# A change to a kernel

A Trainium2 kernel in Tile. Each change is traced through the code before it is run; then its result is given, and at the end why.

## The inputs

The reference program's inputs, by name, type and shape:

~~~text
x: float32 [4, 384, 32, 32]
L0_conv_x_proj_weight: float32 [4, 44, 384]
L0_conv_dt_projs_weight: float32 [4, 384, 12]
L0_conv_dt_projs_bias: float32 [4, 384]
L0_conv_A_logs: float32 [1536, 16]
L0_conv_Ds: float32 [1536]
L0_conv_ln_weight: float32 [384]
L0_conv_ln_bias: float32 [384]
L1_attn_qkv_w: float32 [384, 1152]
L1_attn_qkv_b: float32 [1152]
L1_attn_proj_w: float32 [384, 384]
L1_attn_proj_b: float32 [384]
L1_attn_gate: float32 [384]
L1_ffn_gate_w: float32 [384, 4]
L1_ffn_gate_b: float32 [4]
L1_ffn_w1: float32 [4, 384, 1536]
L1_ffn_b1: float32 [4, 1536]
L1_ffn_w2: float32 [4, 1536, 384]
L1_ffn_b2: float32 [4, 384]
~~~

## The kernel

This version passes the check below. Parts that the changes do not touch are left out, as marked.

~~~python
from contextlib import ExitStack
import numpy as np
import concourse.bass as bass
import concourse.tile as tile
from concourse import mybir
from concourse.bass import ts
from concourse.masks import make_identity
from concourse._compat import with_exitstack
F32 = mybir.dt.float32
AF = mybir.ActivationFunctionType
ALU = mybir.AluOpType
AX = mybir.AxisListType
PSUM = bass.MemoryType.PSUM
P = 128
B, D, HH, WW = 4, 384, 32, 32
L = HH * WW
T = D // P
HB = 512
NH = L // HB
KG, NS, R = 4, 16, 12
XR = R + 2 * NS
GROUPS = 32
GC = D // GROUPS
HEADS, HD, WIN = 6, 64, 64
JB = P // 32
NB = T * JB
SG = 4
NG = NS // SG
LQ = L // 4
KW = WIN + P
NE, HID = 4, 4 * D
CH = 384
NCH, HT = HID // CH, CH // P
MB = 2 * L // P + NE - 1
NT = L // P
NROW, NHS, NWT = 11, 4, 8
EARLY, LATER = -6.0, 6.0
LEAD = 0.6
HID_RANK = 2
GELU_BIAS = EARLY
FAVOUR = 1.0
CORES = 1
NEG = -1.0e30
def bcast(ap, n):
    return ap.unsqueeze(1).to_broadcast([ap.shape[0], n, ap.shape[1]])
def bcast_last(ap, n):
    return ap.unsqueeze(2).to_broadcast([ap.shape[0], ap.shape[1], n])
def flat(ap):
    return ap.rearrange("p a b -> p (a b)")
def colmajor(ap):
    return ap.rearrange("p (h w) -> p w h", w=WW)
class Stock:
    def __init__(self, m, pool, tag, n, shape):
        self.m, self.free = m, []
        self.tags, self.queue = {}, []
        self.add(pool, tag, n, shape)
    def add(self, pool, tag, n, shape):
        self.free += [(pool, f"{tag}{i}", shape, 0.0) for i in range(n)]
    def now(self, name):
        pool, tag, shape, t = self.free.pop(0)
        ap = pool.tile(shape, F32, tag=tag, name=name)
        self.tags[id(ap)] = pool, tag, shape, ap
        self.m.written[ap.tensor.name] = t, None
        return ap
    def take(self, name, rank=1, n=1):
        me = [n, rank]
        self.queue.append(me)
        self.queue.sort(key=lambda q: q[1])
        yield lambda: len(self.free) >= n and (n > 1 or self.first() is me)
        self.queue.remove(me)
        got = [self.now(name) for _ in range(n)]
        return got if n > 1 else got[0]
    def first(self):
        return next(me for me in self.queue if me[0] == 1)
    def give(self, *tiles):
        for ap in tiles:
            pool, tag, shape, ap = self.tags.pop(id(ap))
            name = ap.tensor.name
            t = max(self.m.written.pop(name)[0], self.m.read.pop(name, (0.0, None))[0])
            self.free.append((pool, tag, shape, t))
class Op:
    def __init__(self, eng, outs, ins, cost, table, size):
        self.eng, self.outs, self.ins, self.cost, self.table, self.size = eng, outs, ins, cost, table, size
        self.work = 0.0
TABLES = {AF.Exp: "exp", AF.Ln: "ln", AF.Gelu: "gelu", AF.Sqrt: "sqrt"}
TABLE_LOAD = 1.3
class Calls(list):
    def __getattr__(self, op):
        return lambda *a, **k: self.append((op, a, k))
class Engine:
    def __init__(self, m, name, real):
        self.m, self.name, self.real = m, name, real
    def __getattr__(self, op):
        return lambda *a, **k: self.run(op, a, k)
    def run(self, op, a, k):
        yield self.ask(op, a, k)
        return getattr(self.real, op)(*a, **k)
    def all(self, calls):
        asked = [self.ask(*c) for c in calls]
        outs, ins = ([ap for o in asked for ap in getattr(o, side)] for side in ("outs", "ins"))
        whole = Op(self.name, outs, ins, sum(o.cost for o in asked), None, 0)
        whole.work = sum(o.work for o in asked)
        yield whole
        for op, a, k in calls:
            getattr(self.real, op)(*a, **k)
    def ask(self, op, a, k):
# ... lines 107 to 127 left out
        elif self.name == "pe":
            cost = max(n, 90) * (0.00088 if op == "transpose" else 0.00176)
            if outs[0].shape[0] == 32:
                cost *= 0.51
            if ins[0].shape[0] < 32:
                cost *= 0.6
        elif self.name == "act":
            cost = 0.08 + 0.00085 * n + 0.1 * sum(hasattr(k.get(v), "tensor") for v in ("bias", "scale"))
# ... lines 136 to 141 left out
        else:
            cost = 0.17 + 0.00198 * n if "scan" in op else 0.14 + 0.00105 * n
            if n < 256 and not any(v.space == PSUM for v in outs + ins):
                cost += 0.5
        asked = Op(self.name, outs, ins, cost, table, size)
        if self.name == "pe":
            asked.work = cost * min(ins[0].shape[0], P) / P if outs[0].shape[0] > 32 else 0.5 * cost
        return asked
def _nbytes(ap):
    n = 4
    for s in ap.shape:
        n *= s
    return n
HOP = 0.15
DMA_RATE, DMA_TIME = 0.38e6, 2.2
class Machine:
    def __init__(self, nc):
        self.clock = dict(pe=0.0, act=0.0, dve=0.0, pool=0.0, sp=0.0)
        self.busy = dict(self.clock)
        self.written, self.read = {}, {}
        self.dram, self.worked = {}, {}
        self.dma, self.table, self.t, self.reach = 0.0, None, 0.0, 0.0
        self.pending = {e: [] for e in self.clock}
        self.waiting = []
        self.pe, self.act, self.dve = Engine(self, "pe", nc.tensor), Engine(self, "act", nc.scalar), Engine(self, "dve", nc.vector)
        self.pool, self.sp = Engine(self, "pool", nc.gpsimd), Engine(self, "sp", nc.sync)
    def span(self, ap):
        lo = ap.offset
        if not isinstance(lo, int):
            return 0, 1 << 60
        return lo, lo + sum(s * (n - 1) for s, n in ap.ap) + 1
    def ready(self, op):
        t = 0.0
        for ap in op.ins:
            t = max(t, self.when(ap, op.eng, False))
        for ap in op.outs:
            t = max(t, self.when(ap, op.eng, True))
        return t
    def margin(self, op, bias):
        return MARGIN if bias and op.eng in QUEUES else 0.0
    def when(self, ap, eng, write):
        name = ap.tensor.name
        if name in self.dram:
            lo, hi = self.span(ap)
            return max([t for l, h, t, w in self.dram[name] if l < hi and lo < h and (w or write)], default=0.0)
        t, e = self.written.get(name, (0.0, None))
        t += HOP if e != eng else 0.0
        if write:
            r, e = self.read.get(name, (0.0, None))
            t = max(t, r + (HOP if e != eng else 0.0))
        return t
    def settled(self, *tiles):
        names = [ap.tensor.name for ap in tiles]
        return lambda: max(self.written.get(n, (0.0, None))[0] for n in names) <= self.t + SOON
    def account(self, op, start):
# ... lines 197 to 201 left out
        if e == "pe":
            left, end = op.cost, start
            while left > 0:
                n = int(end / WINDOW)
                f = 1.0 if self.worked.get(n - 1, 0.0) > WINDOW / 3 else COLD
                step = min(left * f, (n + 1) * WINDOW - end + 1e-6)
                self.worked[n] = self.worked.get(n, 0.0) + op.work * step / f / op.cost
                left, end = left - step / f, end + step
# ... lines 210 to 222 left out
        self.reach = max(self.reach, end)
    def spawn(self, gen, bias=0.0, done=None):
        self.step(gen, bias, done)
    def step(self, gen, bias, done):
        while True:
            try:
# ... lines 229 to 236 left out
            if not r():
                self.waiting.append((r, gen, bias, done))
                return
    def together(self, gens, most, bias=0.0):
        gens, state = list(gens), dict(active=0)
        def ended():
            state["active"] -= 1
        while gens or state["active"]:
            while gens and state["active"] < most:
                state["active"] += 1
                self.spawn(gens.pop(0), bias, ended)
            yield lambda: state["active"] < (most if gens else 1)
    def choose(self, eng):
        c, now = self.pending[eng], self.clock[eng]
        t0 = max(now, min(p[0] for p in c))
        able = [p for p in c if p[0] <= t0 + 0.05]
        if eng == "act":
            same = [p for p in able if p[2].table in (None, self.table)]
            late = [p for p in able if p[2].table not in (None, self.table) and t0 - p[0] > PATIENCE]
            able = late or same or able
        best = min(able, key=lambda p: p[0] + p[1])
        return t0, best
    def run(self):
        while True:
# ... lines 261 to 274 left out
            if best is None:
                if not self.waiting or self.t > self.reach:
                    break
                self.t += 0.5
# ... lines 279 to 290 left out
PATIENCE = 3.0
SOON = 0.5
WINDOW, COLD = 3.413, 1.9
MARGIN, QUEUES = 1.0, ("sp",)
# ... lines 295 to 302 left out
):
    nc = tc.nc
    const = ctx.enter_context(tc.tile_pool(name="const", bufs=1))
    dram = ctx.enter_context(tc.tile_pool(name="dram", bufs=2, space=bass.MemoryType.DRAM))
    def const_load(src, shape, name):
        dst = const.tile(shape, F32, name=name)
        nc.sync.dma_start(dst, src)
        return dst
# ... lines 311 to 313 left out
    lnw_sb = const_load(lnw, [P, T], "lnw_sb")
    lnb_sb = const_load(lnb, [P, T], "lnb_sb")
# ... lines 316 to 322 left out
    ident = const.tile([P, P], F32, name="ident")
    make_identity(nc, ident)
    eps = const.tile([P, 1], F32, name="eps")
    nc.vector.memset(eps, 1e-5)
    dsum = const.tile([P, T], F32, name="dsum")
    nc.vector.tensor_reduce(dsum, ds_sb.rearrange("p k t -> p t k"), AX.X, ALU.add)
    fold = const.tile([P, 32], F32, name="fold")
    nc.vector.tensor_reduce(fold, ident.rearrange("p (d s) -> p d s", s=SG), AX.X, ALU.add)
    gm = const.tile([P, T, GROUPS], F32, name="gm")
# ... lines 332 to 340 left out
    gt_sb = const.tile([GROUPS, D], F32, name="gt_sb")
# ... lines 342 to 350 left out
    mask = const.tile([P, KW], F32, name="mask")
# ... lines 352 to 360 left out
    ones = const.tile([P, P], F32, name="ones")
    nc.vector.memset(ones, 1.0)
    before = const.tile([P, P], F32, name="before")
    nc.gpsimd.memset(before, 1.0)
    nc.gpsimd.affine_select(
        before, before, pattern=[[1, P]], compare_op=ALU.is_gt, fill=0.0,
        base=0, channel_multiplier=-1,
    )
    count = const.tile([P, MB], F32, name="count")
    count_p = const.tile([P, NT], F32, name="count_p")
    a4 = const.tile([P, KG, T, JB, NG], F32, name="a4")
    m = Machine(nc)
    ps_a = ctx.enter_context(tc.tile_pool(name="ps_a", bufs=1, space=PSUM))
    ps_b = ctx.enter_context(tc.tile_pool(name="ps_b", bufs=1, space=PSUM))
    das_ = Stock(m, ps_a, "dA", 2, [P, L])
    banks = Stock(m, ps_b, "ps", 3, [P, HB])
    ybank = Stock(m, ps_b, "yf", 1, [P, HB])
    with tc.tile_pool(name="setup", bufs=1) as setup:
        count_i = setup.tile([P, MB], mybir.dt.int32, name="count_i")
# ... lines 380 to 382 left out
        al_sb = setup.tile([P, KG, T, NS], F32, name="al_sb")
        nc.sync.dma_start(al_sb, alog)
        sel = setup.tile([P, JB, P], F32, name="sel_j")
# ... lines 386 to 391 left out
        own = setup.tile([P, SG], F32, name="own")
        nc.vector.tensor_reduce(own, ident.rearrange("p (d s) -> p s d", s=SG), AX.X, ALU.add)
        for j in range(JB):
# ... lines 395 to 399 left out
            am = setup.tile([P, KG * T * NG, SG], F32, tag="am", name="am")
# ... lines 401 to 409 left out
    work = ctx.enter_context(tc.tile_pool(name="work", bufs=1))
    rp = ctx.enter_context(tc.tile_pool(name="rp", bufs=2))
    zs_ = Stock(m, work, "z", 7, [P, L])
    dtus, dts = (Stock(m, work, n, 2, [P, L]) for n in ("dtu", "dts"))
    bs_, cs_ = (Stock(m, work, n, 4, [P, L]) for n in ("rb", "rc"))
    rows = Stock(m, work, "row", NROW, [P, D])
    xbs, xbts, hss, ybs = (
        Stock(m, work, tag, n, [P, D]) for tag, n in (("xb", 1), ("xbt", 2), ("hs", NHS), ("yb", 1))
    )
    srows = Stock(m, work, "sr", 4 * CORES, [P, D])
    us_all = Stock(m, work, "u", 2, [P, L])
    keys = Stock(m, work, "key", 2, [P, T * KW])
    yps = Stock(m, work, "yp", 3, [P, LQ])
    pts_ = Stock(m, work, "pt", 3, [P, 4 * P])
    wts = Stock(m, work, "wt", NWT, [P, T * CH])
    sts = Stock(m, rp, "st", 4, [P, 6 * NH])
    bbs_ = Stock(m, rp, "bb", 3, [P, HID // P])
    udr = [dram.tile([T, P, L], F32, tag="udr", name="udr") for _ in range(B)]
    xdr = [dram.tile([KG, XR, L], F32, tag="xdr", name="xdr") for _ in range(B)]
    ydr = [dram.tile([T, JB, P, LQ], F32, tag="ydr", name="ydr") for _ in range(B)]
    t1dr = [dram.tile([P, T, L], F32, tag="t1dr", name="t1dr") for _ in range(B)]
    t2dr = [dram.tile([P, T, L], F32, tag="t2dr", name="t2dr") for _ in range(B)]
    tkdr = [dram.tile([NT, P, D], F32, tag="tkdr", name="tkdr") for _ in range(B)]
    xsdr = [dram.tile([MB * P, D], F32, name="xsdr", tag=f"xs{n}", bufs=1) for n in range(2)]
    ysdr = [dram.tile([MB * P, D], F32, tag="ysdr", name="ysdr") for _ in range(B)]
    wl1 = dram.tile([NE, NCH, P, T * CH], F32, name="wl1", bufs=1)
    wl2 = dram.tile([NE, NCH, P, HT * D], F32, name="wl2", bufs=1)
    pwl = dram.tile([P, T * D], F32, name="pwl", bufs=1)
    ORDER = (1, 3, 0, 2)
    turns = [(b, ORDER[ki]) for b in range(B) for ki in range(KG)]
    blocks = [(i, t, j) for i in range(len(turns)) for t in range(T) for j in range(JB)]
    NSLOT = len(blocks) * NG
    TS, IS = JB * NG, NB * NG
    AHEAD = 3
    xds, dtws, bcs, dtrs, spreads = {}, {}, {}, {}, {}
    zs, das, ready = {}, {}, set()
    have = set()
    count_of = dict(scan=0, times=0)
    pe, act, dve, pool, sp = m.pe, m.act, m.dve, m.pool, m.sp
    def scans(n):
        return lambda: count_of["scan"] >= n
    def copy(dst, src):
        if on_vector():
            yield from dve.tensor_copy(dst, src)
        else:
            yield from act.copy(dst, src)
    def on_vector():
        lead = FAVOUR if count_of["scan"] < NSLOT else 0.1
        return m.clock["dve"] + lead < m.clock["act"]
# ... lines 459 to 461 left out
        wv = w.rearrange("p (t o) -> p t o", t=T)
# ... lines 463 to 465 left out
        ps = yield from banks.take("ps_pb")
        mm = Calls()
# ... lines 468 to 499 left out
    def group_norm(b):
        yield scans(max(b * KG * IS - 80, 0))
        us_ = us_all if b else zs_
        mv = rp.tile([P, T, 2], F32, tag="mv", name="mv", bufs=1)
        def moments(t):
            u = yield from us_.take("xn")
            yield from sp.dma_start(u, x[b, ts(t, P)].rearrange("p h w -> p (h w)"))
            st = yield from sts.take("st")
            for h in range(NH):
                yield from dve.bn_stats(st[:, 6 * h : 6 * h + 6], u[:, ts(h, HB)])
            yield from dve.bn_aggr(mv[:, t, :], st)
            us_.give(u)
            sts.give(st)
        yield from m.together([moments(t) for t in range(T)], T if b == 0 else 1, EARLY)
        g = rp.tile([P, 5, T], F32, tag="g", name="g", bufs=1)
        mean, g_mean, dev, g_rstd, g_off = (g[:, n, :] for n in range(5))
        yield from dve.tensor_copy(mean, mv[:, :, 0])
        gs = rp.tile([GROUPS, 2], F32, tag="gs", name="gs")
        ps = yield from banks.take("ps_gm", 0)
        for n, src in enumerate((mean, dev)):
# ... lines 520 to 529 left out
            if src is mean:
                yield from dve.tensor_copy(g_mean, ps[:, :T])
                yield from dve.tensor_tensor(dev, mean, g_mean, ALU.subtract)
                yield from dve.tensor_tensor(dev, dev, dev, ALU.mult)
                yield from dve.tensor_tensor(dev, dev, mv[:, :, 1], ALU.add)
        yield from act.activation(g_rstd, ps[:, :T], AF.Sqrt, bias=eps)
        banks.give(ps)
        yield from dve.reciprocal(g_rstd, g_rstd)
        yield from dve.scalar_tensor_tensor(g_off, g_mean, -1.0, g_rstd, ALU.mult, ALU.mult)
        def normal(t):
            u = yield from us_.take("un")
            yield from sp.dma_start(u, x[b, ts(t, P)].rearrange("p h w -> p (h w)"))
            yield from act.activation(
                u, u, AF.Identity, bias=g_off[:, t : t + 1], scale=g_rstd[:, t : t + 1]
            )
            yield from sp.dma_start(udr[b][t], u)
            yd = yield from zs_.take("yd")
            yield from act.activation(yd, u, AF.Copy, scale=dsum[:, t : t + 1])
            us_.give(u)
            for j in range(JB):
                yield from sp.dma_start(
                    ydr[b][t, j].rearrange("(q d) l -> d q l", q=4),
                    yd[32 * j : 32 * j + 32, :].rearrange("d (q l) -> d q l", q=4),
                )
            zs_.give(yd)
        yield from m.together([normal(t) for t in range(T)], T if b == 0 else 1, EARLY)
        have.add(("u", b))
        def project(pair):
            xos = yield from zs_.take("xo", n=2)
            for h in range(NH):
# ... lines 560 to 583 left out
        yield from m.together([project(pair) for pair in (0, 1)], 2 if b == 0 else 1, EARLY)
    def turn_loads():
        for i, (b, k) in enumerate(turns):
            yield lambda: ("x", b, k) in have and (i == 0 or (i - 1, T - 1) in dtrs)
            xd = work.tile([32 + R, HB], F32, tag="xd", name="xd")
            dtw_sb = work.tile([32 + R, D], F32, tag="dtw", name="dtw_sb")
            for h in range(NH):
                r = slice(32 * h, 32 * h + R)
                yield from sp.dma_start(xd[r], xdr[b][k, :R, ts(h, HB)])
                yield from sp.dma_start(dtw_sb[r], dtw[:, k])
            xds[i], dtws[i] = xd, dtw_sb
    def state_rows(c):
        for i, (b, k) in enumerate(turns):
            for g in range(NG):
                yield lambda: ("x", b, k) in have
                bc = yield from (cs_ if c else bs_).take("bc")
                r = R + c * NS + SG * g
                yield from sp.dma_start(
                    bc, xdr[b][k, r : r + SG, :].unsqueeze(0).to_broadcast([32, SG, L])
                )
                bcs[i, g, c] = bc
    def time_steps():
        for i, (b, k) in enumerate(turns):
            for t in range(T):
# ... lines 608 to 610 left out
                e = work.tile([P, L], F32, tag="e", name="e")
                dt = work.tile([P, L], F32, tag="dt", name="dt")
# ... lines 613 to 652 left out
                dtr = dram.tile([2, P, L], F32, tag="dtr", name="dtr", bufs=4)
# ... lines 654 to 656 left out
    def spread(c):
        for n, (i, t, j) in enumerate(blocks):
            yield lambda: (i, t) in dtrs
            dst = yield from (dtus if c else dts).take("dts")
            yield from sp.dma_start(
                dst, dtrs[i, t][c, 32 * j : 32 * j + 32, :].unsqueeze(1).to_broadcast([32, SG, L])
            )
            spreads[n, c] = dst
    def times_b():
        for s in range(NSLOT):
            n, g = divmod(s, NG)
            i = blocks[n][0]
            yield lambda: (
                (n, 1) in spreads and (i, g, 0) in bcs and s <= count_of["scan"] + AHEAD
            )
            z = yield from zs_.take("z", 0)
            yield from pool.tensor_tensor(z, spreads[n, 1], bcs[i, g, 0], ALU.mult)
            zs[s] = z
            count_of["times"] += 1
            if g == NG - 1:
                dtus.give(spreads.pop((n, 1)))
            if n % NB == NB - 1:
                bs_.give(bcs.pop((i, g, 0)))
    def decay():
        for s in range(NSLOT):
            n, g = divmod(s, NG)
            i, t, j = blocks[n]
            yield lambda: (n, 0) in spreads
            da = yield from das_.take("dA")
            yield from act.activation(
                da, spreads[n, 0], AF.Exp, scale=a4[:, turns[i][1], t, j, g : g + 1]
            )
            das[s] = da
            if g == NG - 1:
                dts.give(spreads.pop((n, 0)))
    def times_c(s, h, on_pool):
        n, g = divmod(s, NG)
        i = blocks[n][0]
        yield lambda: (i, g, 1) in bcs
        if on_pool:
            yield from pool.tensor_tensor(zs[s], zs[s], bcs[i, g, 1], ALU.mult)
        else:
            yield from dve.tensor_tensor(zs[s], h, bcs[i, g, 1], ALU.mult)
            das_.give(h)
        if n % NB == NB - 1:
            cs_.give(bcs.pop((i, g, 1)))
        ready.add(s)
    def scan():
        for s in range(NSLOT):
            n, g = divmod(s, NG)
            i = blocks[n][0]
            yield lambda: s in zs and s in das
            z, da = zs[s], das.pop(s)
            on_pool = count_of["times"] >= min(s + AHEAD, NSLOT) and m.clock["pool"] < m.clock["dve"] + LEAD
            h = z if on_pool else da
            if turns[i][1] >= 2:
                yield from dve.tensor_tensor_scan(
                    h[:, ::-1], da[:, ::-1], z[:, ::-1], 0.0, ALU.mult, ALU.add
                )
            else:
                yield from dve.tensor_tensor_scan(h, da, z, 0.0, ALU.mult, ALU.add)
            count_of["scan"] = s + 1
            if g == 0:
                m.spawn(fold_y(n), EARLY)
            if on_pool:
                das_.give(da)
                m.spawn(times_c(s, h, True))
            else:
                yield from times_c(s, h, False)
        ended.append(True)
        yield lambda: len(das_.free) == 2
        for stock in (banks, ybank):
            stock.free.append(das_.free.pop(0))
    ended = []
    def fold_y(n):
        i, t, j = blocks[n]
        b, k = turns[i]
        prev = yield from yps.take("yp")
        yield from sp.dma_start(prev, ydr[b][t, j])
        ps = None
        for g in range(NG):
            yield lambda: n * NG + g in ready
            z = zs[n * NG + g]
            yield m.settled(z)
            mm = Calls()
            if ps is None:
                ps = yield from banks.take("ps_y", 0)
                y = ps[:, :LQ]
                mm.matmul(y, ident, prev, start=True, stop=False)
            for q in range(4):
                if k % 2:
                    rhs = z.rearrange("p (w h) -> p h w", h=HH)[:, ts(q, HH // 4), :]
                else:
                    rhs = z[:, ts(q, LQ)]
                mm.matmul(y[32 * q : 32 * q + 32, :], fold, rhs, start=False, stop=g == NG - 1)
            yield from pe.all(mm)
            zs_.give(zs.pop(n * NG + g))
        yield from act.copy(prev, y)
        banks.give(ps)
        yield from sp.dma_start(ydr[b][t, j], prev)
        yps.give(prev)
        folded[b] = folded.get(b, 0) + 1
        if folded[b] == KG * NB:
            have.add(("scan", b))
    folded = {}
    def three(name, src):
        yield m.settled(src)
        ps = yield from banks.take(name)
        mm = Calls()
        for t in range(T):
            mm.transpose(ps[:, ts(t, P)], src[:, ts(t, P)], ident)
        yield from pe.all(mm)
        return ps
    def stats(mv, a, src):
        st = yield from sts.take("st6")
        yield from dve.bn_stats(st[:, :6], src)
        yield from dve.bn_aggr(mv[:, a, :], st[:, :6])
        sts.give(st)
    def deviation(mv, n):
        rs = rp.tile([P, NT], F32, tag=f"rs{n}", name="rs")
        nm = rp.tile([P, NT], F32, tag=f"nm{n}", name="nm")
        ps = yield from banks.take("ps_rs")
        v = ps[:, :NT]
        yield from act.activation(v, mv[:, :, 1], AF.Sqrt, bias=eps)
        yield from dve.reciprocal(v, v)
        yield from dve.scalar_tensor_tensor(nm, mv[:, :, 0], -1.0, v, ALU.mult, ALU.mult)
        yield from act.copy(rs, v)
        banks.give(ps)
        return rs, nm
    def tokens(name, src, a):
        dst = yield from rows.take(name)
        yield from sp.dma_start(
            dst[:, :D].rearrange("p (t l) -> p t l", t=T), src[:, :, ts(a, P)]
        )
        return dst
    def front(b):
        mv0 = rp.tile([P, NT, 2], F32, tag="mv0", name="mv0")
        mv1 = rp.tile([P, NT, 2], F32, tag="mv1", name="mv1")
        def load_y(a):
            dst = yield from rows.take("yl")
            q, r = divmod(a, NT // 4)
            for t in range(T):
                yield from sp.dma_start(
                    dst[:, ts(t, P)], ydr[b][t, :, 32 * q : 32 * q + 32, ts(r, P)]
                )
            return dst
        def first(a):
            yl = yield from load_y(a)
            ps = yield from three("ps_y0", yl)
            rows.give(yl)
            yield from stats(mv0, a, ps[:, :D])
            banks.give(ps)
        def second(a):
            yl = yield from load_y(a)
            xr = yield from rows.take("xr")
            yn = yield from rows.take("yn")
            yield from sp.dma_start(
                xr[:, :D].rearrange("p (t l) -> p t l", t=T),
                x[b].rearrange("(t p) h w -> p t (h w)", p=P)[:, :, ts(a, P)],
            )
            ps = yield from three("ps_y1", yl)
            rows.give(yl)
            yield from act.activation(
                yn[:, :D], ps[:, :D], AF.Identity, bias=nm0[:, a : a + 1], scale=rs0[:, a : a + 1]
            )
            banks.give(ps)
            g = yield from three("ps_g", yn)
            rows.give(yn)
            for t in range(T):
                yield from act.activation(
                    g[:, ts(t, P)], g[:, ts(t, P)], AF.Gelu,
                    bias=lnb_sb[:, t : t + 1], scale=lnw_sb[:, t : t + 1],
                )
            yield from dve.tensor_tensor(xr[:, :D], g[:, :D], xr[:, :D], ALU.add)
            banks.give(g)
            yield from sp.dma_start(
                t1dr[b][:, :, ts(a, P)], xr[:, :D].rearrange("p (t l) -> p t l", t=T)
            )
            ps = yield from three("ps_t", xr)
            rows.give(xr)
            yield from stats(mv1, a, ps[:, :D])
            banks.give(ps)
        yield from m.together([first(a) for a in range(NT)], 4, EARLY)
        rs0, nm0 = yield from deviation(mv0, 0)
        yield from m.together([second(a) for a in range(NT)], 4, EARLY)
        dev1[b] = yield from deviation(mv1, 1)
    dev1, dev2 = {}, {}
    def attention(b):
        mv2 = rp.tile([P, NT, 2], F32, tag="mv2", name="mv2")
        rs, nm = dev1[b]
        kts, vts, core, scored = {}, {}, [], set()
        scale = 1.0 / float(np.sqrt(HD))
        def weights(name, src):
            w = yield from wts.take(name)
            yield from sp.dma_start(w.rearrange("p (t o) -> p t o", t=T), src)
            return w
        qkv = qkvw.rearrange("(t p) o -> p t o", p=P)
        wq = yield from weights("wq", qkv[:, :, :D])
        wk = yield from weights("wk", qkv[:, :, D : 2 * D])
        wv = yield from weights("wv", qkv[:, :, 2 * D :])
        wp = yield from weights("wp", pwl.rearrange("p (t o) -> p t o", t=T))
        def attend(a):
            tt = yield from tokens("tt", t1dr[b], a)
            xn = yield from rows.take("xn")
            ps = yield from three("ps_t1", tt)
            yield from act.activation(
                xn[:, :D], ps[:, :D], AF.Identity, bias=nm[:, a : a + 1], scale=rs[:, a : a + 1]
            )
            banks.give(ps)
            xt = yield from rows.take("xt")
            ps = yield from three("ps_x1", xn)
            rows.give(xn)
            yield from copy(xt[:, :D], ps[:, :D])
            banks.give(ps)
            q = yield from rows.take("q")
# ... lines 872 to 919 left out
            mx = rp.tile([P, 2, HEADS], F32, tag="mx", name="mx")
            sums = rp.tile([P, HEADS], F32, tag="sums", name="sums")
# ... lines 922 to 1029 left out
            )
            ps = yield from three("ps_t2", tt)
            rows.give(tt)
            yield from stats(mv2, a, ps[:, :D])
            banks.give(ps)
            if a == NT - 1:
                keys.give(kts.pop(a))
                rows.give(vts.pop(a))
        yield from m.together([attend(a) for a in range(NT)], 3, EARLY)
        wts.give(wq, wk, wv, wp)
        dev2[b] = yield from deviation(mv2, 2)
    routed = {}
    def route(b):
        rs, nm = dev2[b]
        p = rp.tile([P, NT, NE], F32, tag="p", name="p")
        def logits(a):
            t2 = yield from tokens("t2", t2dr[b], a)
            tk = yield from rows.take("tk")
            ps = yield from three("ps_t3", t2)
            rows.give(t2)
            yield from act.activation(
                tk[:, :D], ps[:, :D], AF.Identity, bias=nm[:, a : a + 1], scale=rs[:, a : a + 1]
            )
            banks.give(ps)
            yield from sp.dma_start(tkdr[b][a], tk[:, :D])
            xt = yield from rows.take("xlt")
            ps = yield from three("ps_xt", tk)
            rows.give(tk)
            yield from copy(xt[:, :D], ps[:, :D])
            mm = Calls()
            for t in range(T):
                mm.matmul(
                    ps[:, D : D + NE], xt[:, ts(t, P)], gw_sb[:, t, :], start=t == 0, stop=t == T - 1
                )
            yield from pe.all(mm)
            rows.give(xt)
            yield from dve.tensor_tensor(p[:, a, :], ps[:, D : D + NE], gb_sb, ALU.add)
            banks.give(ps)
        yield from m.together([logits(a) for a in range(NT)], 4, EARLY)
        ps = yield from banks.take("ps_r")
        at = [0]
        def part(*shape):
            n = int(np.prod(shape))
            v = ps[:, at[0] : at[0] + n]
            at[0] += n
            return v.rearrange("p (a b) -> p a b", a=shape[0]) if len(shape) == 2 else v
# ... lines 1076 to 1080 left out
        r = rp.tile([P, NT], F32, tag="r", name="r")
# ... lines 1082 to 1099 left out
        sel = rp.tile([P, NT, NE], F32, tag="sel", name="sel2", bufs=1)
# ... lines 1101 to 1107 left out
        accs = rp.tile([P, NT + 1, NE], F32, tag="acc", name="acc", bufs=1)
# ... lines 1109 to 1112 left out
        mm = Calls()
# ... lines 1114 to 1117 left out
        nb = rp.tile([P, NE], F32, tag="nb", name="nb")
# ... lines 1119 to 1126 left out
        slot = rp.tile([P, NT, NE], F32, tag="slot", name="slot", bufs=1)
# ... lines 1128 to 1130 left out
        eid = rp.tile([P, MB], mybir.dt.int32, tag="eid", name="eid")
# ... lines 1132 to 1136 left out
        place = rp.tile([P, 2, NT], F32, tag="place", name="place", bufs=1)
        gate = rp.tile([P, 2, NT], F32, tag="gate", name="gate")
        idx = rp.tile([P, 2, NT], mybir.dt.uint32, tag="idx", name="idx")
# ... lines 1140 to 1149 left out
        def scatter(a):
            tk = yield from rows.take("tks")
            yield from sp.dma_start(tk, tkdr[b][a])
            for n in range(2):
                yield from pool.indirect_dma_start(
                    out=xs, out_offset=bass.IndirectOffsetOnAxis(ap=idx[:, n, a : a + 1], axis=0),
                    in_=tk, in_offset=None,
                )
            rows.give(tk)
        yield from m.together([scatter(a) for a in range(NT)], 4, EARLY)
        routed[b] = xs, idx, p, eid, gate
    def experts(b):
        xs, idx, p, eid, gate = routed[b]
        es, bbs, xts, w1s, w2s, hids = {}, {}, {}, {}, {}, {}
        NP = NCH // 2
        left = []
        def turn_in(o, xb):
            xt = yield from xbts.take("xbt")
            ps = yield from three("ps_xb", xb)
            yield from copy(xt[:, :D], ps[:, :D])
            banks.give(ps)
            xts[o] = xt
            xbs.give(xb)
# ... lines 1173 to 1209 left out
        def gelus(o, c, ps, hs):
            for j in range(HT):
                jj = c * HT + j
                yield from act.activation(
                    hs[:, ts(j, P)], ps[:, ts(j, P)], AF.Gelu, bias=bbs[o][:, jj : jj + 1]
                )
            banks.give(ps)
            hids[o, c] = hs
            if c == NCH - 1:
                bbs_.give(bbs.pop(o))
# ... lines 1220 to 1235 left out
        def leave(o, y):
            yb = yield from ybs.take("yb")
            yield from copy(yb[:, :D], y[:, :D])
            ybank.give(y)
            yield from sp.dma_start(ysdr[b][ts(o, P), :], yb[:, :D])
            ybs.give(yb)
            left.append(o)
# ... lines 1243 to 1279 left out
        yield from m.together([one(a) for a in range(NT)], 2, LATER)
        have.add(("out", b))
    def layer1():
        for b in range(B):
            yield lambda: ("scan", b) in have
            for f in (front, attention, route):
                yield lambda: f is not route or b < 2 or ("out", b - 2) in have
                yield from f(b)
    def mixture():
        for b in range(B):
            yield lambda: b in routed
            yield from experts(b)
            m.spawn(combine(b), LATER)
# ... lines 1293 to 1303 left out
def _channels(a):
    a = a.reshape(*a.shape[:-1], T, P)
    return np.moveaxis(a, -1, 0)
def kernel(**inputs):
# ... lines 1308 to 1335 left out
    for name, v in feeds.items():
        v = np.ascontiguousarray(v)
        arrays[f"in_{name}_dram"] = v
        args.append(
            nc.dram_tensor(
# ... lines 1341 to 1343 left out
    args.append(nc.dram_tensor("out_0_dram", (B, D, HH, WW), F32, kind="ExternalOutput").ap())
# ... lines 1345 to 1349 left out
~~~

## The check

Each version is built for the chip and then run in the instruction-level simulator with its race detector on. The run must end, and the outputs must be finite and agree with the reference within bounds. A version can fail by a data race, a semaphore race, a deadlock, NaN or inf, wrong values, a read of memory that it has not written, or a refusal by the build. The simulator fills memory that was never written with NaN and refuses most reads of bytes that still belong to an earlier tile. Tile gives a tile its slot at its first write; tiles of one tag take their slots in the order in which the code first writes them, while other ready work may be reordered; a deadlock over slots is found when the kernel is built.

## Change 1, to the kernel above

~~~diff
--- before.py
+++ after.py
@@ -26,19 +26,20 @@
 NB = T * JB
 SG = 4
 NG = NS // SG
-LQ = L // 4
+LH = L // 2
 KW = WIN + P
 NE, HID = 4, 4 * D
 CH = 384
 NCH, HT = HID // CH, CH // P
 MB = 2 * L // P + NE - 1
 NT = L // P
-NROW, NHS, NWT = 11, 4, 8
+NROW, NHS, NWT = 10, 4, 8
 EARLY, LATER = -6.0, 6.0
 LEAD = 0.6
 HID_RANK = 2
 GELU_BIAS = EARLY
 FAVOUR = 1.0
+TILES, EPS = 3, 1e-5
 CORES = 1
 NEG = -1.0e30
 def bcast(ap, n):
@@ -82,6 +83,7 @@
     def __init__(self, eng, outs, ins, cost, table, size):
         self.eng, self.outs, self.ins, self.cost, self.table, self.size = eng, outs, ins, cost, table, size
         self.work = 0.0
+        self.steady = False
 TABLES = {AF.Exp: "exp", AF.Ln: "ln", AF.Gelu: "gelu", AF.Sqrt: "sqrt"}
 TABLE_LOAD = 1.3
 class Calls(list):
@@ -100,6 +102,7 @@
         outs, ins = ([ap for o in asked for ap in getattr(o, side)] for side in ("outs", "ins"))
         whole = Op(self.name, outs, ins, sum(o.cost for o in asked), None, 0)
         whole.work = sum(o.work for o in asked)
+        whole.steady = asked[-1].steady
         yield whole
         for op, a, k in calls:
             getattr(self.real, op)(*a, **k)
@@ -128,7 +131,7 @@
         elif self.name == "pe":
             cost = max(n, 90) * (0.00088 if op == "transpose" else 0.00176)
             if outs[0].shape[0] == 32:
-                cost *= 0.51
+                cost = 0.108 + 0.000417 * n
             if ins[0].shape[0] < 32:
                 cost *= 0.6
         elif self.name == "act":
@@ -145,6 +148,7 @@
                 cost += 0.5
         asked = Op(self.name, outs, ins, cost, table, size)
         if self.name == "pe":
+            asked.steady = outs[0].shape[0] == 32
             asked.work = cost * min(ins[0].shape[0], P) / P if outs[0].shape[0] > 32 else 0.5 * cost
         return asked
 def _nbytes(ap):
@@ -203,7 +207,7 @@
             left, end = op.cost, start
             while left > 0:
                 n = int(end / WINDOW)
-                f = 1.0 if self.worked.get(n - 1, 0.0) > WINDOW / 3 else COLD
+                f = 1.0 if op.steady or self.worked.get(n - 1, 0.0) > WINDOW / 3 else COLD
                 step = min(left * f, (n + 1) * WINDOW - end + 1e-6)
                 self.worked[n] = self.worked.get(n, 0.0) + op.work * step / f / op.cost
                 left, end = left - step / f, end + step
@@ -324,6 +328,8 @@
     make_identity(nc, ident)
     eps = const.tile([P, 1], F32, name="eps")
     nc.vector.memset(eps, 1e-5)
+    half = const.tile([P, 1], F32, name="half")
+    nc.vector.memset(half, -0.5)
     dsum = const.tile([P, T], F32, name="dsum")
     nc.vector.tensor_reduce(dsum, ds_sb.rearrange("p k t -> p t k"), AX.X, ALU.add)
     fold = const.tile([P, 32], F32, name="fold")
@@ -410,7 +416,7 @@
     work = ctx.enter_context(tc.tile_pool(name="work", bufs=1))
     rp = ctx.enter_context(tc.tile_pool(name="rp", bufs=2))
     zs_ = Stock(m, work, "z", 7, [P, L])
-    dtus, dts = (Stock(m, work, n, 2, [P, L]) for n in ("dtu", "dts"))
+    dtus, dts = (Stock(m, work, n, 4, [P, L]) for n in ("dtu", "dts"))
     bs_, cs_ = (Stock(m, work, n, 4, [P, L]) for n in ("rb", "rc"))
     rows = Stock(m, work, "row", NROW, [P, D])
     xbs, xbts, hss, ybs = (
@@ -419,15 +425,15 @@
     srows = Stock(m, work, "sr", 4 * CORES, [P, D])
     us_all = Stock(m, work, "u", 2, [P, L])
     keys = Stock(m, work, "key", 2, [P, T * KW])
-    yps = Stock(m, work, "yp", 3, [P, LQ])
+    yps = Stock(m, work, "yp", 2, [P, LH])
     pts_ = Stock(m, work, "pt", 3, [P, 4 * P])
     wts = Stock(m, work, "wt", NWT, [P, T * CH])
     sts = Stock(m, rp, "st", 4, [P, 6 * NH])
+    rns = Stock(m, rp, "rn", 6, [P, 4])
     bbs_ = Stock(m, rp, "bb", 3, [P, HID // P])
     udr = [dram.tile([T, P, L], F32, tag="udr", name="udr") for _ in range(B)]
     xdr = [dram.tile([KG, XR, L], F32, tag="xdr", name="xdr") for _ in range(B)]
-    ydr = [dram.tile([T, JB, P, LQ], F32, tag="ydr", name="ydr") for _ in range(B)]
-    t1dr = [dram.tile([P, T, L], F32, tag="t1dr", name="t1dr") for _ in range(B)]
+    ydr = [dram.tile([T, JB, P // 2, LH], F32, tag="ydr", name="ydr") for _ in range(B)]
     t2dr = [dram.tile([P, T, L], F32, tag="t2dr", name="t2dr") for _ in range(B)]
     tkdr = [dram.tile([NT, P, D], F32, tag="tkdr", name="tkdr") for _ in range(B)]
     xsdr = [dram.tile([MB * P, D], F32, name="xsdr", tag=f"xs{n}", bufs=1) for n in range(2)]
@@ -439,6 +445,7 @@
     turns = [(b, ORDER[ki]) for b in range(B) for ki in range(KG)]
     blocks = [(i, t, j) for i in range(len(turns)) for t in range(T) for j in range(JB)]
     NSLOT = len(blocks) * NG
+    SP = 2 * NG
     TS, IS = JB * NG, NB * NG
     AHEAD = 3
     xds, dtws, bcs, dtrs, spreads = {}, {}, {}, {}, {}
@@ -446,6 +453,8 @@
     have = set()
     count_of = dict(scan=0, times=0)
     pe, act, dve, pool, sp = m.pe, m.act, m.dve, m.pool, m.sp
+    def place_of(s):
+        return s // SP * 2 + s % 2, s % SP // 2
     def scans(n):
         return lambda: count_of["scan"] >= n
     def copy(dst, src):
@@ -532,9 +541,9 @@
                 yield from dve.tensor_tensor(dev, mean, g_mean, ALU.subtract)
                 yield from dve.tensor_tensor(dev, dev, dev, ALU.mult)
                 yield from dve.tensor_tensor(dev, dev, mv[:, :, 1], ALU.add)
-        yield from act.activation(g_rstd, ps[:, :T], AF.Sqrt, bias=eps)
+        yield from dve.tensor_scalar(g_rstd, ps[:, :T], EPS, None, ALU.add)
         banks.give(ps)
-        yield from dve.reciprocal(g_rstd, g_rstd)
+        yield from pool.tensor_tensor(g_rstd, g_rstd, half.to_broadcast([P, T]), ALU.pow)
         yield from dve.scalar_tensor_tensor(g_off, g_mean, -1.0, g_rstd, ALU.mult, ALU.mult)
         def normal(t):
             u = yield from us_.take("un")
@@ -548,8 +557,8 @@
             us_.give(u)
             for j in range(JB):
                 yield from sp.dma_start(
-                    ydr[b][t, j].rearrange("(q d) l -> d q l", q=4),
-                    yd[32 * j : 32 * j + 32, :].rearrange("d (q l) -> d q l", q=4),
+                    ydr[b][t, j].rearrange("(q d) l -> d q l", q=2),
+                    yd[32 * j : 32 * j + 32, :].rearrange("d (q l) -> d q l", q=2),
                 )
             zs_.give(yd)
         yield from m.together([normal(t) for t in range(T)], T if b == 0 else 1, EARLY)
@@ -664,7 +673,7 @@
             spreads[n, c] = dst
     def times_b():
         for s in range(NSLOT):
-            n, g = divmod(s, NG)
+            n, g = place_of(s)
             i = blocks[n][0]
             yield lambda: (
                 (n, 1) in spreads and (i, g, 0) in bcs and s <= count_of["scan"] + AHEAD
@@ -679,7 +688,7 @@
                 bs_.give(bcs.pop((i, g, 0)))
     def decay():
         for s in range(NSLOT):
-            n, g = divmod(s, NG)
+            n, g = place_of(s)
             i, t, j = blocks[n]
             yield lambda: (n, 0) in spreads
             da = yield from das_.take("dA")
@@ -690,7 +699,7 @@
             if g == NG - 1:
                 dts.give(spreads.pop((n, 0)))
     def times_c(s, h, on_pool):
-        n, g = divmod(s, NG)
+        n, g = place_of(s)
         i = blocks[n][0]
         yield lambda: (i, g, 1) in bcs
         if on_pool:
@@ -703,7 +712,7 @@
         ready.add(s)
     def scan():
         for s in range(NSLOT):
-            n, g = divmod(s, NG)
+            n, g = place_of(s)
             i = blocks[n][0]
             yield lambda: s in zs and s in das
             z, da = zs[s], das.pop(s)
@@ -716,7 +725,7 @@
             else:
                 yield from dve.tensor_tensor_scan(h, da, z, 0.0, ALU.mult, ALU.add)
             count_of["scan"] = s + 1
-            if g == 0:
+            if s % SP == 0:
                 m.spawn(fold_y(n), EARLY)
             if on_pool:
                 das_.give(da)
@@ -731,31 +740,34 @@
     def fold_y(n):
         i, t, j = blocks[n]
         b, k = turns[i]
+        rows_y = ydr[b][t, j : j + 2].rearrange("j r l -> (j r) l")
         prev = yield from yps.take("yp")
-        yield from sp.dma_start(prev, ydr[b][t, j])
+        yield from sp.dma_start(prev, rows_y)
         ps = None
         for g in range(NG):
-            yield lambda: n * NG + g in ready
-            z = zs[n * NG + g]
-            yield m.settled(z)
+            s = n // 2 * SP + 2 * g
+            yield lambda: s in ready and s + 1 in ready
+            pair = zs[s], zs[s + 1]
+            yield m.settled(*pair)
             mm = Calls()
             if ps is None:
                 ps = yield from banks.take("ps_y", 0)
-                y = ps[:, :LQ]
-                mm.matmul(y, ident, prev, start=True, stop=False)
-            for q in range(4):
-                if k % 2:
-                    rhs = z.rearrange("p (w h) -> p h w", h=HH)[:, ts(q, HH // 4), :]
-                else:
-                    rhs = z[:, ts(q, LQ)]
-                mm.matmul(y[32 * q : 32 * q + 32, :], fold, rhs, start=False, stop=g == NG - 1)
+                mm.matmul(ps, ident, prev, start=True, stop=False)
+            for n_z, z in enumerate(pair):
+                for h in range(2):
+                    if k % 2:
+                        rhs = z.rearrange("p (w h) -> p h w", h=HH)[:, ts(h, HH // 2), :]
+                    else:
+                        rhs = z[:, ts(h, LH)]
+                    q = 32 * (2 * n_z + h)
+                    mm.matmul(ps[q : q + 32, :], fold, rhs, start=False, stop=g == NG - 1)
             yield from pe.all(mm)
-            zs_.give(zs.pop(n * NG + g))
-        yield from act.copy(prev, y)
+            zs_.give(zs.pop(s), zs.pop(s + 1))
+        yield from act.copy(prev, ps)
         banks.give(ps)
-        yield from sp.dma_start(ydr[b][t, j], prev)
+        yield from sp.dma_start(rows_y, prev)
         yps.give(prev)
-        folded[b] = folded.get(b, 0) + 1
+        folded[b] = folded.get(b, 0) + 2
         if folded[b] == KG * NB:
             have.add(("scan", b))
     folded = {}
@@ -767,85 +779,31 @@
             mm.transpose(ps[:, ts(t, P)], src[:, ts(t, P)], ident)
         yield from pe.all(mm)
         return ps
-    def stats(mv, a, src):
-        st = yield from sts.take("st6")
-        yield from dve.bn_stats(st[:, :6], src)
-        yield from dve.bn_aggr(mv[:, a, :], st[:, :6])
-        sts.give(st)
-    def deviation(mv, n):
-        rs = rp.tile([P, NT], F32, tag=f"rs{n}", name="rs")
-        nm = rp.tile([P, NT], F32, tag=f"nm{n}", name="nm")
-        ps = yield from banks.take("ps_rs")
-        v = ps[:, :NT]
-        yield from act.activation(v, mv[:, :, 1], AF.Sqrt, bias=eps)
-        yield from dve.reciprocal(v, v)
-        yield from dve.scalar_tensor_tensor(nm, mv[:, :, 0], -1.0, v, ALU.mult, ALU.mult)
-        yield from act.copy(rs, v)
+    def norm(ps):
+        rn = yield from rns.take("rn")
+        st = ps[:, D : D + 6]
+        mm = Calls()
+        mm.bn_stats(st, ps[:, :D])
+        mv = ps[:, D + 6 : D + 8]
+        mm.bn_aggr(mv, st)
+        mm.tensor_scalar(rn[:, 2:3], mv[:, :1], -1.0, None, ALU.mult)
+        mm.tensor_scalar(rn[:, 3:], mv[:, 1:], EPS, None, ALU.add)
+        yield from dve.all(mm)
+        mm = Calls()
+        mm.tensor_tensor(rn[:, :1], rn[:, 3:], half, ALU.pow)
+        mm.tensor_tensor(rn[:, 1:2], rn[:, 2:3], rn[:, :1], ALU.mult)
+        yield from pool.all(mm)
+        return rn
+    def normal_of(dst, ps):
+        rn = yield from norm(ps)
+        yield from act.activation(dst[:, :D], ps[:, :D], AF.Identity, bias=rn[:, 1:2], scale=rn[:, :1])
         banks.give(ps)
-        return rs, nm
-    def tokens(name, src, a):
-        dst = yield from rows.take(name)
-        yield from sp.dma_start(
-            dst[:, :D].rearrange("p (t l) -> p t l", t=T), src[:, :, ts(a, P)]
-        )
-        return dst
-    def front(b):
-        mv0 = rp.tile([P, NT, 2], F32, tag="mv0", name="mv0")
-        mv1 = rp.tile([P, NT, 2], F32, tag="mv1", name="mv1")
-        def load_y(a):
-            dst = yield from rows.take("yl")
-            q, r = divmod(a, NT // 4)
-            for t in range(T):
-                yield from sp.dma_start(
-                    dst[:, ts(t, P)], ydr[b][t, :, 32 * q : 32 * q + 32, ts(r, P)]
-                )
-            return dst
-        def first(a):
-            yl = yield from load_y(a)
-            ps = yield from three("ps_y0", yl)
-            rows.give(yl)
-            yield from stats(mv0, a, ps[:, :D])
-            banks.give(ps)
-        def second(a):
-            yl = yield from load_y(a)
-            xr = yield from rows.take("xr")
-            yn = yield from rows.take("yn")
-            yield from sp.dma_start(
-                xr[:, :D].rearrange("p (t l) -> p t l", t=T),
-                x[b].rearrange("(t p) h w -> p t (h w)", p=P)[:, :, ts(a, P)],
-            )
-            ps = yield from three("ps_y1", yl)
-            rows.give(yl)
-            yield from act.activation(
-                yn[:, :D], ps[:, :D], AF.Identity, bias=nm0[:, a : a + 1], scale=rs0[:, a : a + 1]
-            )
-            banks.give(ps)
-            g = yield from three("ps_g", yn)
-            rows.give(yn)
-            for t in range(T):
-                yield from act.activation(
-                    g[:, ts(t, P)], g[:, ts(t, P)], AF.Gelu,
-                    bias=lnb_sb[:, t : t + 1], scale=lnw_sb[:, t : t + 1],
-                )
-            yield from dve.tensor_tensor(xr[:, :D], g[:, :D], xr[:, :D], ALU.add)
-            banks.give(g)
-            yield from sp.dma_start(
-                t1dr[b][:, :, ts(a, P)], xr[:, :D].rearrange("p (t l) -> p t l", t=T)
-            )
-            ps = yield from three("ps_t", xr)
-            rows.give(xr)
-            yield from stats(mv1, a, ps[:, :D])
-            banks.give(ps)
-        yield from m.together([first(a) for a in range(NT)], 4, EARLY)
-        rs0, nm0 = yield from deviation(mv0, 0)
-        yield from m.together([second(a) for a in range(NT)], 4, EARLY)
-        dev1[b] = yield from deviation(mv1, 1)
-    dev1, dev2 = {}, {}
-    def attention(b):
-        mv2 = rp.tile([P, NT, 2], F32, tag="mv2", name="mv2")
-        rs, nm = dev1[b]
+        rns.give(rn)
+    def tokens(b):
         kts, vts, core, scored = {}, {}, [], set()
         scale = 1.0 / float(np.sqrt(HD))
+        p = rp.tile([P, NT, NE], F32, tag="p", name="p", bufs=B)
+        logits[b] = p
         def weights(name, src):
             w = yield from wts.take(name)
             yield from sp.dma_start(w.rearrange("p (t o) -> p t o", t=T), src)
@@ -855,17 +813,33 @@
         wk = yield from weights("wk", qkv[:, :, D : 2 * D])
         wv = yield from weights("wv", qkv[:, :, 2 * D :])
         wp = yield from weights("wp", pwl.rearrange("p (t o) -> p t o", t=T))
-        def attend(a):
-            tt = yield from tokens("tt", t1dr[b], a)
-            xn = yield from rows.take("xn")
-            ps = yield from three("ps_t1", tt)
-            yield from act.activation(
-                xn[:, :D], ps[:, :D], AF.Identity, bias=nm[:, a : a + 1], scale=rs[:, a : a + 1]
+        def tile(a):
+            w = yield from rows.take("yl")
+            tt = yield from rows.take("tt")
+            hf, r = divmod(a, NT // 2)
+            for t in range(T):
+                yield from sp.dma_start(
+                    w[:, ts(t, P)], ydr[b][t, :, 32 * hf : 32 * hf + 32, ts(r, P)]
+                )
+            yield from sp.dma_start(
+                tt[:, :D].rearrange("p (t l) -> p t l", t=T),
+                x[b].rearrange("(t p) h w -> p t (h w)", p=P)[:, :, ts(a, P)],
             )
-            banks.give(ps)
+            ps = yield from three("ps_y0", w)
+            yield from normal_of(w, ps)
+            g = yield from three("ps_g", w)
+            for t in range(T):
+                yield from act.activation(
+                    g[:, ts(t, P)], g[:, ts(t, P)], AF.Gelu,
+                    bias=lnb_sb[:, t : t + 1], scale=lnw_sb[:, t : t + 1],
+                )
+            yield from dve.tensor_tensor(tt[:, :D], g[:, :D], tt[:, :D], ALU.add)
+            banks.give(g)
+            ps = yield from three("ps_t", tt)
+            yield from normal_of(w, ps)
             xt = yield from rows.take("xt")
-            ps = yield from three("ps_x1", xn)
-            rows.give(xn)
+            ps = yield from three("ps_x1", w)
+            rows.give(w)
             yield from copy(xt[:, :D], ps[:, :D])
             banks.give(ps)
             q = yield from rows.take("q")
@@ -1029,32 +1003,14 @@
                 t2dr[b][:, :, ts(a, P)], tt[:, :D].rearrange("p (t l) -> p t l", t=T)
             )
             ps = yield from three("ps_t2", tt)
-            rows.give(tt)
-            yield from stats(mv2, a, ps[:, :D])
-            banks.give(ps)
             if a == NT - 1:
                 keys.give(kts.pop(a))
                 rows.give(vts.pop(a))
-        yield from m.together([attend(a) for a in range(NT)], 3, EARLY)
-        wts.give(wq, wk, wv, wp)
-        dev2[b] = yield from deviation(mv2, 2)
-    routed = {}
-    def route(b):
-        rs, nm = dev2[b]
-        p = rp.tile([P, NT, NE], F32, tag="p", name="p")
-        def logits(a):
-            t2 = yield from tokens("t2", t2dr[b], a)
-            tk = yield from rows.take("tk")
-            ps = yield from three("ps_t3", t2)
-            rows.give(t2)
-            yield from act.activation(
-                tk[:, :D], ps[:, :D], AF.Identity, bias=nm[:, a : a + 1], scale=rs[:, a : a + 1]
-            )
-            banks.give(ps)
-            yield from sp.dma_start(tkdr[b][a], tk[:, :D])
+            yield from normal_of(tt, ps)
+            yield from sp.dma_start(tkdr[b][a], tt[:, :D])
             xt = yield from rows.take("xlt")
-            ps = yield from three("ps_xt", tk)
-            rows.give(tk)
+            ps = yield from three("ps_xt", tt)
+            rows.give(tt)
             yield from copy(xt[:, :D], ps[:, :D])
             mm = Calls()
             for t in range(T):
@@ -1065,7 +1021,12 @@
             rows.give(xt)
             yield from dve.tensor_tensor(p[:, a, :], ps[:, D : D + NE], gb_sb, ALU.add)
             banks.give(ps)
-        yield from m.together([logits(a) for a in range(NT)], 4, EARLY)
+        yield from m.together([tile(a) for a in range(NT)], TILES, EARLY)
+        wts.give(wq, wk, wv, wp)
+    logits = {}
+    routed = {}
+    def route(b):
+        p = logits.pop(b)
         ps = yield from banks.take("ps_r")
         at = [0]
         def part(*shape):
@@ -1282,7 +1243,7 @@
     def layer1():
         for b in range(B):
             yield lambda: ("scan", b) in have
-            for f in (front, attention, route):
+            for f in (tokens, route):
                 yield lambda: f is not route or b < 2 or ("out", b - 2) in have
                 yield from f(b)
     def mixture():
~~~

### Trace

1. Hunks in order.
- Constants: `LQ` becomes `LH` = 512, `NROW` goes 11 to 10, `TILES, EPS = 3, 1e-5` is new.
- `Op.steady` and the PE costs change only the planning model, so they can move emission order.
- `half` is a const [P,1] tile of -0.5.
- `dtu` and `dts` get 4 slots each. `yp` has 2 slots of [P,512]. `rn` has 6 tags of [P,4]. `ydr` becomes [T,JB,64,512]. `t1dr` goes.
- `place_of` renumbers the slots used by times_b, decay, times_c and scan.
- group_norm takes its inverse root by `pow` on gpsimd.
- `fold_y` folds two blocks into one PSUM bank.
- `front`, `attention` and the logits part of `route` merge into `tokens`, using `norm` and `normal_of`.

2. Slot numbering. SP = 8. s=0..7 gives (n,g) = (0,0),(1,0),(0,1),(1,1),(0,2),(1,2),(0,3),(1,3). s=8 gives (2,0). The slot count is 16*12*4 = 768, so s=767 gives 95*2+1 = 191, g = 3, the last block. JB=4 is even, so a pair shares i and t, and j is 0 or 2. Every (n,g) occurs once.

3. Does a lifetime end too early in times_b or decay? A `dtu` tile of block n is given at g=3 (s=6 or 7 within the pair), its last use. `bs_` is given at n%12==11, and (10,g) is at the slot just before (11,g) in the same sequential generator. The interleaving needs two live spreads per stream; four slots exist, and `spread` fills them in n order. These are sound.

4. times_c is different, because a pool version is spawned and runs beside the scan. For s even (n=10) on the pool and s+1 (n=11) on the vector engine, `cs_.give(bcs.pop((i, g, 1)))` can run while the pool call for s is asked but not emitted. Can the next turn's DMA into that slot be emitted first? On_pool demands `count_of["times"] >= min(s + AHEAD, NSLOT)` and a pool clock at most 0.6 ahead. Taking about 2.25 us per pool multiply, with slots s+3 and s+4 both served first, the pool call starts near D0+5.1. The vector engine scans s to D0+2.2 and s+1 to D0+4.4, and multiplies to about D0+5.6; the slot's free time includes that read, so the refill starts no earlier. The margin is thin, but the pool call precedes it under these costs. The loop in `run` is partly unseen, so some risk remains.

5. A missing bcs key? The call for s evaluates `bcs[i, g, 1]` when its generator is stepped, before s+1 can pop it. If the key is late, both wait, with s earlier in the waiting list. No KeyError follows on the printed lines.

6. fold_y indices. It is spawned at s%8==0 with n even. `s = n // 2 * SP + 2 * g` gives 0,2,4,6 for n=0, matching place_of. For n=190 it is 760..766 plus one. Rows q = 0,32,64,96 are block j half 0, half 1, block j+1 half 0, half 1. `rows_y` flattens (j r) with r=64 = 32*half + d, the layout group_norm stores with q=2. For odd k the moving operand is [P,16,32] = 512 elements, and the output [32,512] fills one 2 KiB bank.

7. Accumulation. `mm.matmul(ps, ident, prev, start=True, stop=False)` writes all 128 partitions and 512 columns. By the Trainium skill's PSUM page, its first flag clears the bank in all four quadrants and sets the bits. Each later start=False fold then adds onto `prev`. No second start lands in the bank until `banks.give(ps)`.

8. Can z run out? times_b holds at most slots scan..scan+3, four tiles, and an incomplete pair adds one or two: six of seven. A fold stalled on a bank also holds its pair, but its rank is 0. `yd` and `xo` take at rank 1 and finish without awaiting a scan on the visible lines. yps has two tiles in FIFO order; the next turn's fold of the same rows is six pairs later, so the earlier store has been emitted and Tile orders the DRAM access. yps held by pairs p and p+1 frees as p ends.

9. `norm` operands. Columns 384:390 hold the statistics and 390:392 the aggregate, inside 512. The transposes write [:, :384] first. Each vector op has one PSUM tensor input, and its fp32 writes suit the PSUM rules. Pool ops touch rn, half and g_rstd only, all SBUF, as the Trainium skill's PSUM page requires of gpsimd. rn[:,2:4] is written before the pool reads it, and rn[:, :2] before the activation. variance + 1e-5 is positive, so pow(-0.5) is finite. The Trainium skill does not say whether gpsimd takes `pow` in a tensor_tensor; that stays a small build risk.

10. `tile(a)`. divmod(a,4): a=0 gives (0,0), a=3 (0,3), a=7 (1,3); `32*hf` selects the half and ts(r,128) its columns, reaching 512. w is filled by three 128-column loads before its transpose, then overwritten by normal_of after it, a dependency Tile tracks. tt holds the t1 sum directly, replacing `t1dr`. After t2 is stored and transposed, tt is overwritten with the normalised token and stored to `tkdr`, whose reader in route follows all tiles. The wait for ("out", b-2) still precedes route; `p` has B=4 buffers, one per batch.

11. Rows: could 10 deadlock? At the xt take a tile holds w, tt and xt, the same three as tt, xn, xt before. Three tiles make nine. The v take lies in omitted lines, as do those of `one`; one row fewer is a real but undecidable pressure.

12. SBUF in bytes for work. Full-length tiles: 7+4+4+4+4+2+2 = 27, 110592. [P,D] tiles with dtw: 23, 35328. keys 4608, yp 4096, pt 6144, wt 36864, xd 2048. Sum 199680. The usable size is about 208 KiB, leaving about 13,150. Printed const tiles come to about 5408 and rp to about 3200, so roughly 4500 bytes remain for unseen tiles. It appears to fit, closely; the full total cannot be formed. PSUM stays 4+3+1 = 8 banks.

13. Weighing. No certain fault was found. Open risks are the rows count, the near-full SBUF, and the early give of the C rows. The riskiest new access is the pool read of `bcs[i, g, 1]` for n=10 beside that give; it is held by the on_pool clock condition and the free time recorded in `give`. The forecast is a pass.

Verdict before the run: it passes the check (chance of passing: 68 in 100).

### Result

The version passed the check. It also gave the right result on a Trainium2 chip.

## Why change 1 passed

A near version deadlocked:

~~~text
DeadlockException: Deadlock detected!
Tile z_15217 (needed by I-15241, InstTensorTensor from kernel.py::99) is waiting for a slot of tag 'z3' of pool 'work' (bufs=1); all of that tag's slots are held by z_14979.
Tile p_13501 (needed by I-15187, InstTensorTensor from kernel.py::99) is waiting for a slot of tag 'p' (without tag= or offset=, a tile's tag is its name) of pool 'rp' (bufs=2); all of that tag's slots are held by p_3038, p_7990.
Tile ps_o_15190 (needed by I-15194, InstMatmult from kernel.py::108) is waiting for a slot of tag 'ps0' of pool 'ps_b' (bufs=1); all of that tag's slots are held by ps_xt_15152.
[cut]
~~~

From that version to this one (the hunks that bear on the fault; 5 others are left out):

~~~diff
--- before.py
+++ after.py
@@ -797,5 +803,5 @@
         kts, vts, core, scored = {}, {}, [], set()
         scale = 1.0 / float(np.sqrt(HD))
-        p = rp.tile([P, NT, NE], F32, tag="p", name="p")
+        p = rp.tile([P, NT, NE], F32, tag="p", name="p", bufs=B)
         logits[b] = p
         def weights(name, src):
~~~

The easiest place to break was the router tile `p`. The change moves `p` from `route` into `tokens`. `layer1` holds back only `route` until `("out", b - 2) in have`; `tokens(2)` may therefore write its `p` while batches 0 and 1 still hold theirs, since `routed[b]` carries `p` onward. `bufs=B` gives four slots for four batches, so no write to `p` waits for an earlier batch.

The near version left `p` at the pool's two slots. Its message says so: `p_13501` waits for tag 'p' (bufs=2), held by `p_3038` and `p_7990`. These are likely batches 2, 0 and 1. I-15187 is likely the router add into `p[:, a, :]`, which also reads `ps_xt`; that would explain why `ps_xt_15152` keeps 'ps0' and `ps_o_15190` waits. The z3 wait is likely a further link of the stall. The one differing hunk that is printed adds the `p` slots with `bufs=B`; 5 others are left out as not bearing on the fault.

In the starting kernel `p` was created inside `route`, behind that wait, so two slots were enough. The deciding rule, that a tile needs a free slot of its tag at its first write, is stated in the check and shown in the message.

The trace in hindsight. The forecast was right. Step 10 came nearest: "`p` has B=4 buffers, one per batch" is correct, but it sits beside the `route` wait without noting that `tokens` runs ahead of it. Step 13 omits `p` from the risks and ranks the C-row read first.

Step 4 rests on a guess: the Pool cost of 2.25 us is not printed, nor is much of `run`. Steps 8 and 11 rest partly on left-out lines. Step 12 recounts correctly: 199680 bytes, then 5408 and 3200 with 32-byte padding, leave about 4500.

The pass settles, for this build, the `pow` doubt of step 9, the ten rows and the SBUF fit. It does not prove step 4's timing argument.

To carry over. When a merge moves a tile's first write ahead of a wait that limited how many batches were live, recount that tag's slots against the batches that can now hold one.
